# A change to a kernel

A Trainium2 kernel in raw Bass. Each change is traced through the code before it is run; then its result is given, and at the end why.

## The inputs

From the reference program:

~~~python
kernel_name = 'mk_vit_tower_cls_d1_tok_img512_r4_086c2f'
~~~

The reference program's inputs, by name, type and shape:

~~~text
x: float32 [64, 2, 104, 104]
cls_tok: float32 [1, 1, 128]
L0_tok_gamma: float32 [10, 104, 104]
L0_tok_beta: float32 [10, 104, 104]
L0_tok_W: float32 [128, 10, 8, 8]
L0_tok_b: float32 [128]
L0_attn_Wq: float32 [128, 128]
L0_attn_Wk: float32 [128, 128]
L0_attn_Wv: float32 [128, 128]
L0_attn_memory0: float32 [128, 128]
L0_ffn_W: float32 [7, 160, 160]
L0_ffn_b: float32 [7, 160]
~~~

## The kernel

This version passes the check below. Parts that the changes do not touch are left out, as marked.

~~~python
from contextlib import ExitStack
import concourse.bass as bass
from concourse import mybir
F32 = mybir.dt.float32
F32R = mybir.dt.float32r
ALU = mybir.AluOpType
ACT = mybir.ActivationFunctionType
AX = mybir.AxisListType
P = 128
B = 64
E = 128
S = 104
HALF = 4
N = S // (2 * HALF)
PATCHES = N * N
SHIFTS = 5
LR = 0.01
LN_EPS = 1e-5
TOK_EPS = 1e-7
PIXELS = 2 * SHIFTS * S * S
TILES = (PATCHES + 1) // 2
PER_GROUP = 4
# ... lines 23 to 29 stand in the diff
ROW_SLOTS = 4
ROW = (N + N + 1) * B
RING = 2 * N
G_SLOTS = 10
VALUE_SLOTS = 6
STATE_SLOTS = 4
H_SLOTS = 4
H2_SLOTS = 4
OUT_SLOTS = 3
PRODUCTS = 3
TERM_ROWS = PRODUCTS * TOKENS * 2
STAT_CHUNKS = [(0, 28), (28, 24), (52, 12), (64, 16), (80, 12), (92, 12)]
STATS = [(0, 4, "mid", 3), (100, 4, "mid", 3), (0, 4, "edge", 2), (100, 4, "edge", 2),
         (4, 48, "edge", 3), (52, 48, "edge", 3)] + [(4 * q, 4, "mid", 5) for q in range(1, 25)]
WQ, WK, WV, MEM, IDENT, SAME, BIAS, OWN = range(8)
def tokens_of(g):
    return range(TOKENS * g, min(TOKENS * g + TOKENS, PATCHES))
def tiles_of(g):
    return range(PER_GROUP * g, min(PER_GROUP * g + PER_GROUP, TILES))
def pieces(g):
    cuts, out = [tokens_of(g)[0], tokens_of(g)[-1] + 1], []
    cuts[1:1] = [t for t in tokens_of(g)[1:] if t % RING == 0]
    for a, z in zip(cuts, cuts[1:]):
        mid = a + (z - a + 1) // 2 if z - a > 4 else z
        out += [(a, mid - a)] + ([(mid, z - mid)] if mid < z else [])
# ... lines 55 to 78 stand in the diff
        def sb(name, shape, dtype=F32):
            return ctx.enter_context(nc.sbuf_tensor(name, shape, dtype))
        def pb(name):
            return ctx.enter_context(nc.psum_tensor(name, [P, 512], F32))
        def sem(name):
            return ctx.enter_context(nc.semaphore(name))
        images = sb("images", [P, S, S])
        rows = sb("rows", [P, ROW_SLOTS, 2 * N + 1, B])
        gam = sb("gam", [P, SHIFTS, PATCHES])
        bet = sb("bet", [P, SHIFTS, PATCHES])
        wt = sb("wt", [P, SHIFTS, E])
        small = sb("small", [P, 8, E])
        scaled = sb("scaled", [P, SHIFTS, RING, B])
        g_t = sb("g_t", [P, G_SLOTS, COLS])
        g_high = sb("g_high", [P, 2, COLS], F32R)
        g_low = sb("g_low", [P, 2, COLS], F32R)
        values = sb("values", [P, VALUE_SLOTS, 2, E])
        mixed = sb("mixed", [P, VALUE_SLOTS, 2, E])
        state = sb("state", [P, STATE_SLOTS, 2, E])
# ... lines 98 to 106 stand in the diff
        wq_c = sb("wq_c", [P, E])
        wk_c = sb("wk_c", [P, E])
        w_stats = sb("w_stats", [P, 2, 6])
        w_mv = sb("w_mv", [P, 2, 2])
# ... lines 111 to 119 stand in the diff
        cls_col = sb("cls_col", [P, 1])
        cls_t = sb("cls_t", [P, P])
        cls_h = sb("cls_h", [P, E])
        cls_h2 = sb("cls_h2", [P, E])
        cls_result = sb("cls_result", [P, E])
        ln1_stats = sb("ln1_stats", [P, TILES + 1, 6])
        ln1_mv = sb("ln1_mv", [P, TILES + 1, 2])
        ln1_var = sb("ln1_var", [P, TILES + 1])
        rho = sb("rho", [P, TILES + 1])
        ln2_stats = sb("ln2_stats", [P, TILES + 1, 6])
# ... lines 130 to 137 left out
        h2 = [spare[:, (H_SLOTS + i) * width:(H_SLOTS + i + 1) * width] for i in range(H2_SLOTS)]
        result = [spare[:, (H_SLOTS + H2_SLOTS + i) * width:(H_SLOTS + H2_SLOTS + i + 1) * width]
                  for i in range(OUT_SLOTS)]
        conv_ps = [pb("conv0"), pb("conv1")]
        turn_ps = pb("turn")
        vr_ps = pb("vr_ps")
# ... lines 144 to 149 stand in the diff
        weight_in = sem("weight_in")
        beta_in = sem("beta_in")
        first_offsets_in = sem("first_offsets_in")
        row_in = [sem(f"row_in{i}") for i in range(ROW_SLOTS)]
        images_in = [sem(f"images_in{i}") for i in range(len(STAT_CHUNKS))]
        terms_parked = sem("terms_parked")
        terms_in = sem("terms_in")
        mixed_in = [sem(f"mixed_in{i}") for i in range(VALUE_SLOTS)]
# ... lines 158 to 163 stand in the diff
        weight_means_ready = sem("weight_means_ready")
        centered = sem("centered")
        products_done = sem("products_done")
        w_vr_ready = sem("w_vr_ready")
        w_high_ready = sem("w_high_ready")
        w_low_ready = sem("w_low_ready")
        cls_t_ready = sem("cls_t_ready")
# ... lines 171 to 173 left out
        terms_zero = sem("terms_zero")
        stats_step = sem("stats_step")
        sums_ready = sem("sums_ready")
        image_sums_done = sem("image_sums_done")
        image_var_ready = sem("image_var_ready")
        image_power_ready = sem("image_power_ready")
        scale_parts_step = sem("scale_parts_step")
        scale_cols_zero = sem("scale_cols_zero")
        scale_cols_ready = sem("scale_cols_ready")
        scale_rows_done = sem("scale_rows_done")
        own_scales_ready = sem("own_scales_ready")
        scaled_first = sem("scaled_first")
# ... lines 186 to 198 left out
        rho_ready = sem("rho_ready")
        vr_done = sem("vr_done")
        vr_ready = sem("vr_ready")
        state_done = sem("state_done")
        state_ready = sem("state_ready")
        out_done = sem("out_done")
        h2_ready = sem("h2_ready")
        ln2_stats_ready = sem("ln2_stats_ready")
# ... lines 207 to 215 left out
        def wait_scaled(eng, s, a, n):
            last = (a + n - 1) // N
            if a // N == 0:
                eng.wait_ge(scaled_first, s + 1)
            if last > 0:
                eng.wait_ge(scaled_rows, SHIFTS * (last - 1) + s + 1)
        def wait_group(eng, g):
            if g < EARLY:
# ... lines 224 to 226 left out
        def tile_of(buf, slots, t):
            at = (t % PER_GROUP) * E
            return buf[t // PER_GROUP % slots][:, at:at + E]
        def scale_shift(eng, r, s):
            offsets = (r if s < 3 else r - 1) % ROW_SLOTS
            right = N + (s - 1) % 2
            window = rows[:, r % ROW_SLOTS, 0:N] if s == 0 else rows[:, offsets, right:right + N]
            gains = gam[:, s, r * N:r * N + N].unsqueeze(2).to_broadcast([P, N, B])
            at = r % 2 * N
            return eng.tensor_tensor(scaled[:, s, at:at + N], window, gains, ALU.mult)
        block = ctx.enter_context(nc.Block())
        @block.sync
        def _(sp):
            def load_row(r):
                if r >= ROW_SLOTS:
                    sp.wait_ge(scaled_rows, SHIFTS * (r - 3))
                sp.dma_start(rows[:, r % ROW_SLOTS], x_windows[:, r]).then_inc(row_in[r % ROW_SLOTS], 16)
            def load_images(i):
                row, count = STAT_CHUNKS[i]
                sp.dma_start(images[:, row:row + count], x_rows[:, row:row + count]).then_inc(images_in[i], 16)
            def mix(t):
                sp.wait_ge(vr_ready, tile_no(t))
                if t >= 0:
                    sp.dma_start(mixed[0:B, t % VALUE_SLOTS], values[0:B, t % VALUE_SLOTS]).then_inc(
                        mixed_in[t % VALUE_SLOTS], 16)
                if t + 1 < TILES:
                    after = (t + 1) % VALUE_SLOTS
                    sp.dma_start(mixed[B:P, after], values[B:P, t % VALUE_SLOTS]).then_inc(mixed_in[after], 16)
            def store(g):
                sp.wait_ge(result_ready, g + 1)
                count = len(tiles_of(g))
                block_of = result[g % OUT_SLOTS].rearrange("p (k e) -> p k e", e=E)
                for half in range(2 if count > 1 else 1):
# ... lines 260 to 271 stand in the diff
                load_images(i)
# ... lines 273 to 281 stand in the diff
                    next_row += 1
                if 0 <= t + PER_GROUP < TILES:
                    mix(t + PER_GROUP)
                if t % PER_GROUP == 0 and t // PER_GROUP >= 3:
                    g = t // PER_GROUP - 3
                    if g == 0:
                        sp.wait_ge(result_ready, 1)
                        sp.dma_start(out[:, 0], cls_result[B:P]).then_inc(cls_stored, 16)
                    store(g)
            for g in range((TILES + 1) // PER_GROUP - 2, GROUPS):
                store(g)
            for i in range(OUT_SLOTS):
                total = sum(16 * (2 if len(tiles_of(g)) > 1 else 1) for g in range(GROUPS) if g % OUT_SLOTS == i)
                sp.wait_ge(stored[i], total)
            sp.wait_ge(cls_stored, 16)
        @block.tensor
        def _(pe):
            def conv(item):
                g, s, a, n = item
# ... lines 301 to 303 left out
                at, first = (a - tokens_of(g)[0]) * B, s == 0 and a == tokens_of(g)[0]
                last = pe.matmul(conv_ps[g % 2][:, at:at + n * B], wt[:, s], scaled[:, s, a % RING:a % RING + n],
                                 start=first, stop=(g < EARLY and s == SHIFTS - 1), skip_group_check=True)
                if a + n == tokens_of(g)[-1] + 1:
                    last.then_inc(conv_step, 1)
                    if s == SHIFTS - 1 and g >= EARLY:
                        cols = len(tokens_of(g)) * B
                        pe.matmul(conv_ps[g % 2][:, 0:cols], terms[:, g], own_scales[:, 0:cols], start=False, stop=True,
                                  skip_group_check=True).then_inc(group_done, 1)
            def conv_shifts(g, a, z):
                for item in conv_items(g):
                    if a <= item[1] < z:
                        conv(item)
            def late_conv(t, half):
                share = [i for i, st in enumerate(ITEM_STEPS) if st == t]
                mid = (len(share) + 1) // 2
                for i in share[:mid] if half == 0 else share[mid:]:
                    conv(LATE_ITEMS[i])
            def early(g):
                if g > 0:
                    pe.wait_ge(g_whole, g)
                pe.matmul(terms_ps[:, 0:COLS], terms[:, g], own_scales[:], start=True, stop=True).then_inc(early_terms, 1)
            def turn(g):
# ... lines 327 to 329 left out
                for i in range(len(tiles_of(g))):
                    last = pe.transpose(turn_ps[:, i * E:i * E + E], g_t[:, g % G_SLOTS, i * E:i * E + E], small[:, IDENT])
                last.then_inc(turned, 1)
            def vr(t):
                g, at = t // PER_GROUP, (t % PER_GROUP) * E
                pe.wait_ge(low_ready, g + 1)
                pe.wait_ge(vr_ready, tile_no(t) - 1)
                for i, (x, w) in enumerate(((g_low, w_high), (g_high, w_low), (g_high, w_high))):
                    last = pe.matmul(vr_ps[:, 0:2 * E], x[:, g % 2, at:at + E], w[:], start=(i == 0), stop=(i == 2))
                last.then_inc(vr_done, 1)
            def update(t):
                pe.wait_ge(state_ready, tile_no(t) - 1)
                pe.wait_ge(mixed_in[t % VALUE_SLOTS], 32 * (t // VALUE_SLOTS + 1))
                last = pe.matmul(state_ps[:, 0:E], mixed[:, t % VALUE_SLOTS, 0], mixed[:, t % VALUE_SLOTS, 1],
                                 start=False, stop=False, skip_group_check=True)
                if t < TILES - 1:
                    last = pe.matmul(state_ps[:, E:2 * E], values[:, t % VALUE_SLOTS, 0], values[:, t % VALUE_SLOTS, 1],
                                     start=False, stop=False, skip_group_check=True)
                last.then_inc(state_done, 1)
            def read(t):
                pe.wait_ge(state_ready, tile_no(t))
                if t > 0:
                    pe.wait_ge(h2_ready, tile_no(t - 2))
                at = (t % PER_GROUP) * E
                pe.matmul(out_ps[t % 2][:, 0:2 * E], g_t[:, t // PER_GROUP % G_SLOTS, at:at + E],
                          state[:, t % STATE_SLOTS], start=True, stop=True).then_inc(out_done, 1)
            def step(t):
# ... lines 357 to 365 stand in the diff
                    early(g + LEAD + 1)
# ... lines 367 to 372 stand in the diff
            pe.matmul(out_ps[0][:, E:2 * E], center[:], small[:, WV], start=True, stop=True,
# ... lines 374 to 391 stand in the diff
                    for s in range(SHIFTS):
                        last = pe.matmul(ps[0:count, kind * E:kind * E + E], table[:, s, blk * P:blk * P + count],
                                         wt[:, s], start=(kind == 0 and s == 0), stop=(kind == 1 and s == SHIFTS - 1),
                                         skip_group_check=True)
                    if kind == 0:
# ... lines 397 to 417 stand in the diff
            early(0)
            for t in range(START, TILES):
                step(t)
        @block.scalar
        def _(act):
            def group_out(g):
                cols = len(tokens_of(g)) * B
                if g < EARLY:
                    act.wait_ge(conv_step, SHIFTS * (g + 1))
                else:
                    act.wait_ge(group_done, g - EARLY + 1)
                if g >= G_SLOTS:
                    act.wait_ge(out_done, tile_no(tiles_of(g - G_SLOTS)[-1]))
                act.copy(g_t[:, g % G_SLOTS, 0:cols], conv_ps[g % 2][:, 0:cols]).then_inc(g_ready, 1)
            def high(g):
                wait_group(act, g)
                if g >= 2:
                    act.wait_ge(vr_done, tile_no(tiles_of(g - 2)[-1]))
                cols = len(tiles_of(g)) * E
                act.copy(g_high[:, g % 2, 0:cols], g_t[:, g % G_SLOTS, 0:cols]).then_inc(high_ready, 1)
            def rows_out(g):
                act.wait_ge(turned, g + 1)
                if g >= H_SLOTS:
                    act.wait_ge(h2_ready, tile_no(tiles_of(g - H_SLOTS)[-1]))
                cols = len(tiles_of(g)) * E
                act.activation(h[g % H_SLOTS][:, 0:cols], turn_ps[:, 0:cols], ACT.Identity,
                               scale=moments[:, 4:5]).then_inc(h_ready, 1)
            def values_out(t):
                act.wait_ge(vr_done, tile_no(t))
                act.wait_ge(rho_ready, t // PER_GROUP + 2)
                act.activation(values[:, t % VALUE_SLOTS].rearrange("p a e -> p (a e)"), vr_ps[:, 0:2 * E], ACT.Identity,
                               scale=rho[:, t + 1:t + 2]).then_inc(vr_ready, 1)
            def state_out(t):
                act.wait_ge(state_done, tile_no(t))
                act.copy(state[:, t % STATE_SLOTS].rearrange("p a e -> p (a e)"),
                         state_ps[:, 0:2 * E]).then_inc(state_ready, 1)
            def finish(t):
# ... lines 455 to 458 left out
                last = act.activation(tile_of(result, OUT_SLOTS, t), tile_of(h2, H2_SLOTS, t), ACT.Identity,
                                      scale=ln2_gain[:, t + 1:t + 2], bias=ln2_shift[:, t + 1:t + 2])
                if t == tiles_of(g)[-1]:
                    last.then_inc(result_ready, 1)
            def finish_cls():
                act.wait_ge(ln2_affine_ready, 1)
                act.activation(cls_result[:], cls_h2[:], ACT.Identity, scale=ln2_gain[:, 0:1], bias=ln2_shift[:, 0:1])
            def step(t):
# ... lines 467 to 469 left out
                if i == 0 and g + LEAD < GROUPS:
# ... lines 471 to 475 left out
                if t >= 0 and i == 0 and g + LEAD < GROUPS:
                    rows_out(g + LEAD)
                if i == 1 and g >= 2:
                    for k in tiles_of(g - 2)[:2]:
                        finish(k)
                if i >= 2 and g >= 2:
                    finish(tiles_of(g - 2)[i])
                if t == 2 * PER_GROUP - 1:
                    finish_cls()
# ... lines 485 to 526 stand in the diff
                finish(k)
        @block.vector
        def _(dve):
            def whole(g):
                dve.wait_ge(early_terms, g + 1)
                dve.wait_ge(g_ready, g + 1)
                dve.tensor_tensor(g_t[:, g % G_SLOTS], terms_ps[:, 0:COLS], g_t[:, g % G_SLOTS],
                                  ALU.add).then_inc(g_whole, 1)
            def ln1_stats_of(g, tiles, last=False):
                dve.wait_ge(h_ready, g + 1)
                for t in tiles:
                    op = dve.bn_stats(ln1_stats[:, t + 1], tile_of(h, H_SLOTS, t))
# ... lines 539 to 545 left out
            def ln1_variance(g):
                a, z = tiles_of(g)[0] + 1, tiles_of(g)[-1] + 2
                dve.wait_ge(ln1_mv_ready, g + 2)
                dve.tensor_scalar(ln1_var[:, a:z], ln1_mv[:, a:z, 1], powers[:, 7:8], moments[:, 3:4], ALU.add,
                                  ALU.mult).then_inc(ln1_var_ready, 1)
            def add_out(t):
                dve.wait_ge(out_done, tile_no(t))
                if t % PER_GROUP == 0 and t // PER_GROUP >= H2_SLOTS:
                    dve.wait_ge(result_ready, t // PER_GROUP - H2_SLOTS + 1)
                for half in range(2):
                    a = half * B
                    last = dve.scalar_tensor_tensor(tile_of(h2, H2_SLOTS, t)[a:a + B],
                                                    out_ps[t % 2][a:a + B, half * E:half * E + E], rho[a:a + B, t + 1:t + 2],
                                                    tile_of(h, H_SLOTS, t)[a:a + B], ALU.mult, ALU.add)
                last.then_inc(h2_ready, 1)
# ... lines 561 to 566 stand in the diff
                for c in range(a, z):
                    last = dve.bn_aggr(ln2_mv[:, c], ln2_stats[:, c])
                last.then_inc(ln2_mv_ready, 1)
            def ln2_variance(g):
                a, z = ln2_cols(g)
                dve.wait_ge(ln2_mv_ready, g + 1)
                dve.tensor_scalar(ln2_var[:, a:z], ln2_mv[:, a:z, 1], LN_EPS, None, ALU.add).then_inc(ln2_var_ready, 1)
            def ln2_affine(g):
                a, z = ln2_cols(g)
                dve.wait_ge(ln2_rstd_ready, g + 1)
                dve.tensor_scalar(ln2_gain[:, a:z], ln2_rstd[:, a:z], 1.0, None, ALU.add)
                dve.scalar_tensor_tensor(ln2_shift[:, a:z], ln2_mv[:, a:z, 0], -1.0, ln2_rstd[:, a:z], ALU.mult,
                                         ALU.mult).then_inc(ln2_affine_ready, 1)
            def step(t):
                g, i = t // PER_GROUP, t % PER_GROUP
# ... lines 582 to 587 stand in the diff
                    ln2_stats_of(t - 2)
                if i == 1 and ahead < GROUPS:
                    ln1_stats_of(ahead, tiles_of(ahead)[:3], last=len(tiles_of(ahead)) == 1)
                if i == 1 and g >= 1:
                    ln2_moments(g - 1)
                    ln2_variance(g - 1)
                if i == 2 and ahead < GROUPS:
                    ln1_moments(ahead)
                    ln1_variance(ahead)
                if i == 2 and ahead + 1 < EARLY:
                    whole(ahead + 1)
                if i == 3 and g >= 1:
                    ln2_affine(g - 1)
            dve.memset(zeros[:], 0.0).then_inc(zeros_ready, 1)
            dve.memset(cls_t[:], 0.0).then_inc(cls_padded, 1)
            dve.memset(cls_h[0:B], 0.0)
# ... lines 604 to 610 stand in the diff
            dve.tensor_scalar(center[:], small[:, IDENT], -1.0 / E, None, ALU.add).then_inc(centered, 1)
# ... lines 612 to 636 stand in the diff
                    if row <= first + n - 1 < row + count:
                        part = images[:, first:first + n]
                        if cols == "mid":
                            part = part[:, :, HALF:S - HALF]
# ... lines 641 to 693 stand in the diff
            for t in range(START, TILES + 1):
                step(t)
            last = GROUPS - 1
            ln2_stats_of(TILES - 1)
            ln2_moments(last)
            ln2_variance(last)
# ... lines 700 to 702 left out
        def _(pool):
            def scale(r, s):
                if s == 0:
                    pool.wait_ge(row_in[r % ROW_SLOTS], 16 * (r // ROW_SLOTS + 1))
                if r >= 2:
                    pool.wait_ge(conv_step, SHIFTS * last_group_of_row(r - 2) + s + 1)
                scale_shift(pool, r, s).then_inc(scaled_rows, 1)
            def low(g):
                pool.wait_ge(high_ready, g + 1)
                cols = len(tiles_of(g)) * E
                pool.tensor_tensor(g_low[:, g % 2, 0:cols], g_t[:, g % G_SLOTS, 0:cols], g_high[:, g % 2, 0:cols],
                                   ALU.subtract).then_inc(low_ready, 1)
            def ln1_power(g):
                a, z = tiles_of(g)[0] + 1, tiles_of(g)[-1] + 2
                pool.wait_ge(ln1_var_ready, g + 2)
                pool.tensor_tensor(rho[:, a:z], ln1_var[:, a:z], powers[:, 0:z - a], ALU.pow).then_inc(rho_ready, 1)
            def ln2_power(g):
                a, z = ln2_cols(g)
                pool.wait_ge(ln2_var_ready, g + 1)
                pool.tensor_tensor(ln2_rstd[:, a:z], ln2_var[:, a:z], powers[:, 0:z - a],
                                   ALU.pow).then_inc(ln2_rstd_ready, 1)
            def step(t):
                g, i = t // PER_GROUP, t % PER_GROUP
                if i == 0 and g + LEAD < GROUPS:
# ... lines 727 to 729 left out
                if i == 3 and g + LEAD < GROUPS:
                    ln1_power(g + LEAD)
                for r, s, st in LATE_SCALES:
                    if st == t:
                        scale(r, s)
            pool.memset(powers[:, 0:6], -0.5)
            pool.memset(powers[:, 6:7], 0.5).then_inc(consts_ready, 1)
            for a, z in ((0, 2), (2, 4), (4, 6), (6, len(STATS))):
                _, n_rows, cols, w = STATS[a]
                count = n_rows * (S - 2 * HALF if cols == "mid" else 2 * HALF)
# ... lines 740 to 746 stand in the diff
            for r in range(1, EARLY_ROWS):
                for s in range(SHIFTS):
                    if r == EARLY_ROWS - 1 and s == 2:
                        pool.wait_ge(image_var_ready, 1)
                        pool.tensor_tensor(moments[:, 4:6], moments[:, 3:4].to_broadcast([P, 2]), powers[:, 5:7],
                                           ALU.pow).then_inc(image_power_ready, 1)
                    scale(r, s)
            for t in range(START, TILES + 1):
                step(t)
            ln2_power(GROUPS - 2)
            ln2_power(GROUPS - 1)
def kernel(x, cls_tok, L0_tok_gamma, L0_tok_beta, L0_tok_W, L0_tok_b, L0_attn_Wq, L0_attn_Wk, L0_attn_Wv,
# ... lines 759 to 768 left out
    offsets = np.zeros((P, N + 1, N + 1, B), np.float32)
    for a in range(2):
        for b in range(2):
            q, src = 32 * (2 * a + b), 32 * (2 * (1 - a) + (1 - b))
            offsets[q:q + 32, 1 - a:1 - a + N, 1 - b:1 - b + N] = patches[src:src + 32]
    smalls = np.zeros((P, 8, E), np.float32)
    smalls[:, WQ], smalls[:, WK] = np.asarray(L0_attn_Wq), np.asarray(L0_attn_Wk)
    smalls[:, WV], smalls[:, MEM] = np.asarray(L0_attn_Wv).T, np.asarray(L0_attn_memory0).T
    smalls[:, IDENT] = np.eye(P)
    smalls[:, SAME] = np.kron(np.eye(B), np.ones((2, 1)))[:, list(range(B)) * 2]
    smalls[0, BIAS] = np.asarray(L0_tok_b)
    smalls[0:TERM_ROWS, OWN, 0:TOKENS] = np.tile(np.repeat(np.eye(TOKENS), 2, axis=0), (PRODUCTS, 1))
    arrays = {
# ... lines 782 to 784 left out
        "gamma": windows(gamma.reshape(SHIFTS, 2, S, S)).reshape(P, SHIFTS, PATCHES),
        "beta": windows(beta.reshape(SHIFTS, 2, S, S)).reshape(P, SHIFTS, PATCHES),
        "weight": w.reshape(E, SHIFTS, 2, 2, HALF, 2, HALF).transpose(3, 5, 2, 4, 6, 1, 0).reshape(P, SHIFTS, E),
        "smalls": smalls,
# ... lines 789 to 795 left out
    args.append(nc.dram_tensor("out", (B, PATCHES + 1, E), F32, kind="ExternalOutput").ap())
    args.append(nc.dram_tensor("parked", (PATCHES, 2, 2, E), F32, kind="Internal").ap())
    tower(nc, *args)
    return run_bass_kernel_spmd(nc, [in_map], core_ids=[0]).results[0]["out"]
~~~

## The check

Each version is built for the chip and then run in the instruction-level simulator with its race detector on. The run must end, and the outputs must be finite and agree with the reference within bounds. A version can fail by a data race, a semaphore race, a deadlock, NaN or inf, wrong values, a read of memory that it has not written, or a refusal by the build. The simulator fills memory that was never written with NaN and refuses most reads of bytes that still belong to an earlier tile. The race detector takes semaphore waits and drains, with what follows from them, as order. Queue order serves between TensorE's matmuls and transposes, except in the row-tile case below; on another engine it does not order a compute instruction's write after an earlier compute instruction's read, whatever the distance. It also counts as data races, when nothing orders them, two engines on one PSUM bank and 32-partition quadrant, reads included; two matmuls from different row tiles of one tiling mode into one bank and quadrant; and two Pool instructions in which different Q7 cores both read or both write the same 16 partitions, the cores being counted from each operand's start partition. A wait on an engine's compute instruction covers its earlier compute instructions. Most reads of SBUF or PSUM bytes last written under another tensor's name are refused, padding included.

## Change 1, to the kernel above

~~~diff
--- before.py
+++ after.py
@@ -23,7 +23,8 @@
 GROUPS = (TILES + PER_GROUP - 1) // PER_GROUP
 TOKENS = 2 * PER_GROUP
 COLS = TOKENS * B
-EARLY = 7
+EARLY = 5
+EARLY_SHIFTS = 2
 LEAD = 2
 START = -LEAD * PER_GROUP
 CONV_END = 71
@@ -55,24 +56,25 @@
     return out
 def conv_items(g):
     return [(g, s, a, n) for s in range(SHIFTS) for a, n in pieces(g)]
-LATE_ITEMS = [item for g in range(EARLY, GROUPS) for item in conv_items(g)]
+LATE_ITEMS = [item for g in range(EARLY - 1, GROUPS) for item in conv_items(g) if g >= EARLY or item[1] >= EARLY_SHIFTS]
 LATE_COST = [n for _, _, _, n in LATE_ITEMS]
+FIRST = (6, 3, 2, 1, 1, 1, 1, 1)
 def late_item_step(i):
-    share = sum(LATE_COST[:i]) / sum(LATE_COST)
-    first = 0.14
-    if share < first:
-        return START + int(share / first * -START)
-    return int((share - first) / (1 - first) * CONV_END)
+    if i < sum(FIRST):
+        return START + next(k for k in range(len(FIRST)) if i < sum(FIRST[:k + 1]))
+    return int(sum(LATE_COST[sum(FIRST):i]) / sum(LATE_COST[sum(FIRST):]) * CONV_END)
 ITEM_STEPS = [late_item_step(i) for i in range(len(LATE_ITEMS))]
-GROUP_STEP = {g: max(st for (gi, _, _, _), st in zip(LATE_ITEMS, ITEM_STEPS) if gi == g) for g in range(EARLY, GROUPS)}
+GROUP_STEP = {g: max(st for (gi, _, _, _), st in zip(LATE_ITEMS, ITEM_STEPS) if gi == g) for g in range(EARLY - 1, GROUPS)}
 def last_group_of_row(r):
     return (N * r + N - 1) // TOKENS
+EARLY_ROWS = 4
+FIRST_SCALES = (-7, -5, -4, -3, -2)
 def scale_step(r, s):
+    if r == EARLY_ROWS:
+        return FIRST_SCALES[s]
     g = last_group_of_row(r - 2)
-    if g < EARLY:
-        return START
-    return 1 + max(st for (gi, si, _, _), st in zip(LATE_ITEMS, ITEM_STEPS) if gi == g and si == s)
-EARLY_ROWS = 5
+    steps = [st for (gi, si, _, _), st in zip(LATE_ITEMS, ITEM_STEPS) if gi == g and si == s]
+    return 1 + max(steps)
 LATE_SCALES = [(r, s, scale_step(r, s)) for r in range(EARLY_ROWS, N) for s in range(SHIFTS)]
 def tower(nc, x_rows, x_windows, first_offsets, gamma, beta, weight, smalls, cls_tok, out, parked):
     with ExitStack() as ctx:
@@ -98,9 +100,8 @@
         terms = sb("terms", [P, GROUPS, E], F32R)
         term_parts = sb("term_parts", [P, 2, 2, 2, E], F32R)
         own_scales = sb("own_scales", [P, COLS], F32R)
-        scale_high = sb("scale_high", [P, 2], F32R)
-        scale_low = sb("scale_low", [P, 2])
         scale_cols = sb("scale_cols", [P, P])
+        row_high = sb("row_high", [P, B], F32R)
         zeros = sb("zeros", [P, E])
         ones = sb("ones", [P, E])
         center = sb("center", [P, E])
@@ -111,9 +112,8 @@
         w_vr = sb("w_vr", [P, 2 * E])
         w_high = sb("w_high", [P, 2 * E], F32R)
         w_low = sb("w_low", [P, 2 * E], F32R)
-        stats = sb("stats", [P, 2 * len(STATS), 3])
         stat_w = sb("stat_w", [P, 2, 2 * len(STATS)])
-        stat_tmp = sb("stat_tmp", [P, 3, 2 * len(STATS)])
+        stat_tmp = sb("stat_tmp", [P, 2, 2 * len(STATS)])
         sums = sb("sums", [P, 2])
         moments = sb("moments", [P, 7])
         powers = sb("powers", [P, 8])
@@ -144,6 +144,8 @@
         state_ps = pb("state_ps")
         out_ps = [pb("out0"), pb("out1")]
         terms_ps = pb("terms_ps")
+        stats = out_ps[1][:, 0:6 * len(STATS)].rearrange("p (a b) -> p a b", b=3)
+        weighted = out_ps[1][:, 6 * len(STATS):8 * len(STATS)]
         small_in = sem("small_in")
         cls_in = sem("cls_in")
         gamma_in = sem("gamma_in")
@@ -158,6 +160,7 @@
         stored = [sem(f"stored{i}") for i in range(OUT_SLOTS)]
         cls_stored = sem("cls_stored")
         consts_ready = sem("consts_ready")
+        ones_ready = sem("ones_ready")
         zeros_ready = sem("zeros_ready")
         cls_padded = sem("cls_padded")
         weight_stats_done = sem("weight_stats_done")
@@ -260,12 +263,13 @@
                     sp.dma_start(out[:, bass.ds(1 + TOKENS * g + half, count, 2)],
                                  block_of[half * B:half * B + B, 0:count]).then_inc(stored[g % OUT_SLOTS], 16)
             sp.dma_start(gam[:], gamma).then_inc(gamma_in, 16)
+            load_row(0)
             sp.dma_start(rows[:, ROW_SLOTS - 1, N:2 * N + 1], first_offsets).then_inc(first_offsets_in, 16)
-            load_row(0)
             sp.dma_start(wt[:], weight).then_inc(weight_in, 16)
-            load_images(0)
+            sp.dma_start(small[:], smalls).then_inc(small_in, 16)
             load_row(1)
             sp.dma_start(bet[:], beta).then_inc(beta_in, 16)
+            load_images(0)
             load_images(1)
             load_row(2)
             for i in range(2, len(STAT_CHUNKS)):
@@ -273,9 +277,15 @@
             sp.wait_ge(scaled_first, SHIFTS)
             load_row(3)
             mix(-1)
-            for r in range(4, EARLY_ROWS):
-                load_row(r)
-            next_row = EARLY_ROWS
+            sp.wait_ge(terms_zero, 1)
+            sp.wait_ge(terms_parked, 32)
+            full = PATCHES // TOKENS
+            for prod, part in enumerate((0, 1, 0)):
+                at, src = prod * 2 * TOKENS, parked[0:full * TOKENS, :, part].rearrange("(g j) k e -> (j k) g e", j=TOKENS)
+                sp.dma_start(terms[at:at + 2 * TOKENS, 0:full].bitcast(F32), src).then_inc(terms_in, 16)
+                sp.dma_start(terms[at:at + 2, full].bitcast(F32), parked[full * TOKENS, :, part]).then_inc(terms_in, 16)
+            load_row(4)
+            next_row = 5
             for t in range(START, TILES + 2):
                 while next_row < N and (next_row - 3 < EARLY_ROWS or scale_step(next_row - 3, SHIFTS - 1) < t):
                     load_row(next_row)
@@ -357,9 +367,12 @@
                 g, i = t // PER_GROUP, t % PER_GROUP
                 if t >= 0:
                     update(t)
+                if t == START:
+                    late_conv(t, 0)
                 if i == 0 and g + LEAD < GROUPS:
                     turn(g + LEAD)
-                late_conv(t, 0)
+                if t > START:
+                    late_conv(t, 0)
                 if 0 <= t + PER_GROUP < TILES:
                     vr(t + PER_GROUP)
                 if i == 1 and g + LEAD + 1 < EARLY:
@@ -367,6 +380,8 @@
                 late_conv(t, 1)
                 if t >= 0:
                     read(t)
+            pe.wait_ge(weight_in, 16)
+            conv_shifts(0, 0, SHIFTS)
             pe.wait_ge(small_in, 16)
             pe.wait_ge(centered, 3)
             pe.matmul(out_ps[0][:, 0:E], wk_c[:], wq_c[:], start=True, stop=True, skip_group_check=True)
@@ -374,18 +389,9 @@
                       skip_group_check=True).then_inc(products_done, 1)
             pe.matmul(state_ps[:, 0:E], wq_c[:], small[:, MEM], start=True, stop=False, skip_group_check=True)
             pe.matmul(state_ps[:, E:2 * E], wq_c[:], small[:, MEM], start=False, stop=False, skip_group_check=True)
-            pe.wait_ge(weight_in, 16)
-            conv_shifts(0, 0, SHIFTS)
-            pe.wait_ge(cls_t_ready, 1)
-            pe.wait_ge(w_vr_ready, 2)
-            pe.matmul(vr_ps[:, 0:2 * E], cls_t[:], w_vr[:], start=True, stop=True).then_inc(vr_done, 1)
-            conv_shifts(1, 0, SHIFTS)
-            pe.wait_ge(vr_ready, 1)
-            pe.matmul(state_ps[:, E:2 * E], values[:, VALUE_SLOTS - 1, 0], values[:, VALUE_SLOTS - 1, 1], start=False,
-                      stop=False, skip_group_check=True).then_inc(state_done, 1)
             pe.wait_ge(gamma_in, 16)
             pe.wait_ge(beta_in, 16)
-            pe.wait_ge(consts_ready, 1)
+            pe.wait_ge(ones_ready, 1)
             for blk, ps in enumerate((turn_ps, terms_ps)):
                 count = P if blk == 0 else PATCHES - P
                 for kind, table in enumerate((bet, gam)):
@@ -397,21 +403,26 @@
                         pe.matmul(ps[0:count, 0:E], ones[:, 0:count], small[:, BIAS], start=False, stop=False,
                                   skip_group_check=True)
                 last.then_inc(tables_done, 1)
+            pe.wait_ge(cls_t_ready, 1)
+            pe.wait_ge(w_vr_ready, 2)
+            pe.matmul(vr_ps[:, 0:2 * E], cls_t[:], w_vr[:], start=True, stop=True).then_inc(vr_done, 1)
+            conv_shifts(1, 0, SHIFTS)
+            pe.wait_ge(vr_ready, 1)
+            pe.matmul(state_ps[:, E:2 * E], values[:, VALUE_SLOTS - 1, 0], values[:, VALUE_SLOTS - 1, 1], start=False,
+                      stop=False, skip_group_check=True).then_inc(state_done, 1)
             conv_shifts(2, 0, SHIFTS)
+            conv_shifts(3, 0, 3)
+            pe.wait_ge(sums_ready, 2)
+            pe.matmul(out_ps[0][:, 2 * E:2 * E + 2], small[:, SAME], sums[:], start=True,
+                      stop=True).then_inc(image_sums_done, 1)
+            conv_shifts(3, 3, SHIFTS)
+            pe.wait_ge(scale_cols_ready, 1)
+            pe.matmul(out_ps[0][:, 0:B], scale_cols[:], small[:, IDENT, 0:B], start=True,
+                      stop=True).then_inc(scale_rows_done, 1)
             pe.wait_ge(state_ready, 1)
             pe.matmul(out_ps[1][:, 0:E], cls_t[:], state[:, STATE_SLOTS - 1, 1], start=True,
                       stop=True).then_inc(out_done, 1)
-            for g in range(3, EARLY - 1):
-                conv_shifts(g, 0, SHIFTS)
-            conv_shifts(EARLY - 1, 0, 2)
-            pe.wait_ge(sums_ready, 2)
-            pe.matmul(out_ps[0][:, 2 * E:2 * E + 2], small[:, SAME], sums[:], start=True,
-                      stop=True).then_inc(image_sums_done, 1)
-            conv_shifts(EARLY - 1, 2, 4)
-            pe.wait_ge(scale_cols_ready, 2)
-            pe.matmul(out_ps[0][:, 0:B], scale_cols[:], small[:, IDENT, 0:B], start=True,
-                      stop=True).then_inc(scale_rows_done, 1)
-            conv_shifts(EARLY - 1, 4, SHIFTS)
+            conv_shifts(EARLY - 1, 0, EARLY_SHIFTS)
             pe.wait_ge(own_scales_ready, 1)
             pe.wait_ge(terms_in, 16 * 2 * PRODUCTS)
             pe.wait_ge(table_low_ready, 2)
@@ -485,42 +496,38 @@
                 for done, st in GROUP_STEP.items():
                     if st == t:
                         group_out(done)
-            act.dma_start(small[:], smalls).then_inc(small_in, 16)
             act.dma_start(cls_col[:], cls_tok.rearrange("(e o) -> e o", o=1)).then_inc(cls_in, 16)
             act.dma_start(cls_h[B:P], cls_tok.partition_broadcast(B)).then_inc(cls_in, 16)
             act.wait_ge(zeros_ready, 1)
             act.copy(terms[:], zeros[:].unsqueeze(1).to_broadcast([P, GROUPS, E])).then_inc(terms_zero, 1)
+            act.wait_ge(scale_cols_zero, 1)
+            group_out(0)
             act.wait_ge(products_done, 1)
             act.copy(w_vr[:, 0:E], out_ps[0][:, 0:E]).then_inc(w_vr_ready, 1)
             act.mul(w_vr[:, E:2 * E], out_ps[0][:, E:2 * E], LR).then_inc(w_vr_ready, 1)
             act.wait_ge(w_vr_ready, 2)
             act.copy(w_high[:], w_vr[:]).then_inc(w_high_ready, 1)
-            group_out(0)
-            act.wait_ge(vr_done, 1)
-            act.wait_ge(rho_ready, 1)
-            act.activation(values[:, VALUE_SLOTS - 1].rearrange("p a e -> p (a e)"), vr_ps[:, 0:2 * E], ACT.Identity,
-                           scale=rho[:, 0:1]).then_inc(vr_ready, 1)
-            group_out(1)
-            act.wait_ge(state_done, 1)
-            act.copy(state[:, STATE_SLOTS - 1, 1], state_ps[:, E:2 * E]).then_inc(state_ready, 1)
             for blk, ps in enumerate((turn_ps, terms_ps)):
                 count = P if blk == 0 else PATCHES - P
                 act.wait_ge(tables_done, blk + 1)
                 act.copy(term_parts[0:count, blk, :, 0],
                          ps[0:count, 0:2 * E].rearrange("p (k e) -> p k e", e=E)).then_inc(table_high_ready, 1)
+            act.wait_ge(vr_done, 1)
+            act.wait_ge(rho_ready, 1)
+            act.activation(values[:, VALUE_SLOTS - 1].rearrange("p a e -> p (a e)"), vr_ps[:, 0:2 * E], ACT.Identity,
+                           scale=rho[:, 0:1]).then_inc(vr_ready, 1)
             for blk in range(2):
                 count = P if blk == 0 else PATCHES - P
                 act.wait_ge(table_low_ready, blk + 1)
                 act.dma_start(parked[blk * P:blk * P + count], term_parts[0:count, blk].bitcast(F32)).then_inc(terms_parked, 16)
-            act.wait_ge(terms_zero, 1)
-            act.wait_ge(terms_parked, 32)
-            full = PATCHES // TOKENS
-            for prod, part in enumerate((0, 0, 1)):
-                at, src = prod * 2 * TOKENS, parked[0:full * TOKENS, :, part].rearrange("(g j) k e -> (j k) g e", j=TOKENS)
-                act.dma_start(terms[at:at + 2 * TOKENS, 0:full].bitcast(F32), src).then_inc(terms_in, 16)
-                act.dma_start(terms[at:at + 2, full].bitcast(F32), parked[full * TOKENS, :, part]).then_inc(terms_in, 16)
-            for g in range(2, EARLY):
-                group_out(g)
+            group_out(1)
+            act.wait_ge(state_done, 1)
+            act.copy(state[:, STATE_SLOTS - 1, 1], state_ps[:, E:2 * E]).then_inc(state_ready, 1)
+            group_out(2)
+            act.wait_ge(image_power_ready, 1)
+            act.copy(scale_cols[:, 0:TERM_ROWS].rearrange("p (r k) -> p r k", k=2),
+                     moments[:, 5:7].unsqueeze(1).to_broadcast([P, TERM_ROWS // 2, 2])).then_inc(scale_cols_ready, 1)
+            group_out(3)
             for t in range(START, TILES):
                 step(t)
             for k in range(tiles_of((TILES - 1) // PER_GROUP - 2)[0], TILES):
@@ -561,6 +568,13 @@
             def ln2_stats_of(t):
                 dve.wait_ge(h2_ready, tile_no(t))
                 dve.bn_stats(ln2_stats[:, t + 1], tile_of(h2, H2_SLOTS, t)).then_inc(ln2_stats_ready, 1)
+            def add_cls():
+                dve.wait_ge(out_done, 1)
+                dve.scalar_tensor_tensor(cls_h2[B:P], out_ps[1][B:P, 0:E], rho[B:P, 0:1], cls_h[B:P], ALU.mult,
+                                         ALU.add).then_inc(h2_ready, 1)
+            def cls_stats():
+                dve.wait_ge(h2_ready, 1)
+                dve.bn_stats(ln2_stats[:, 0], cls_h2[:]).then_inc(ln2_stats_ready, 1)
             def ln2_moments(g):
                 a, z = ln2_cols(g)
                 dve.wait_ge(ln2_stats_ready, z)
@@ -582,6 +596,10 @@
                 ahead = g + LEAD
                 if i == 2 and ahead < GROUPS and len(tiles_of(ahead)) > 1:
                     ln1_stats_of(ahead, tiles_of(ahead)[3:], last=True)
+                if t == -3:
+                    add_cls()
+                if t == -2:
+                    cls_stats()
                 if 0 < t <= TILES:
                     add_out(t - 1)
                 if 1 < t <= TILES:
@@ -604,7 +622,13 @@
             dve.memset(cls_h2[0:B], 0.0)
             dve.memset(scale_cols[:], 0.0).then_inc(scale_cols_zero, 1)
             dve.memset(ones[:], 1.0)
-            dve.memset(powers[:, 7:8], LN_EPS).then_inc(consts_ready, 1)
+            dve.memset(powers[:, 7:8], LN_EPS).then_inc(ones_ready, 1)
+            dve.wait_ge(gamma_in, 16)
+            dve.wait_ge(row_in[0], 16)
+            for s in range(SHIFTS):
+                if s == 3:
+                    dve.wait_ge(first_offsets_in, 16)
+                scale_shift(dve, 0, s).then_inc(scaled_first, 1)
             dve.wait_ge(small_in, 16)
             for i, w in enumerate((WQ, WK)):
                 dve.bn_stats(w_stats[:, i], small[:, w]).then_inc(weight_stats_done, 1)
@@ -612,25 +636,17 @@
             dve.wait_ge(weight_stats_done, 2)
             for i in range(2):
                 dve.bn_aggr(w_mv[:, i], w_stats[:, i]).then_inc(weight_means_ready, 1)
+            dve.wait_ge(weight_means_ready, 2)
+            for i, (w, dst) in enumerate(((WQ, wq_c), (WK, wk_c))):
+                dve.tensor_scalar(dst[:], small[:, w], w_mv[:, i, 0:1], None, ALU.subtract).then_inc(centered, 1)
             dve.wait_ge(cls_in, 32)
             dve.wait_ge(cls_padded, 1)
             dve.tensor_copy(cls_t[:, B:P], cls_col[:].to_broadcast([P, B])).then_inc(cls_t_ready, 1)
-            dve.wait_ge(weight_means_ready, 2)
-            for i, (w, dst) in enumerate(((WQ, wq_c), (WK, wk_c))):
-                dve.tensor_scalar(dst[:], small[:, w], w_mv[:, i, 0:1], None, ALU.subtract).then_inc(centered, 1)
             dve.bn_stats(ln1_stats[:, 0], cls_h[:]).then_inc(ln1_stats_ready, 1)
             dve.wait_ge(ln1_stats_ready, 1)
             dve.bn_aggr(ln1_mv[:, 0], ln1_stats[:, 0]).then_inc(ln1_mv_ready, 1)
             dve.wait_ge(ln1_mv_ready, 1)
             dve.tensor_scalar(ln1_var[:, 0:1], ln1_mv[:, 0, 1:2], LN_EPS, None, ALU.add).then_inc(ln1_var_ready, 1)
-            dve.wait_ge(gamma_in, 16)
-            dve.wait_ge(row_in[0], 16)
-            for s in range(SHIFTS):
-                if s == 3:
-                    dve.wait_ge(first_offsets_in, 16)
-                scale_shift(dve, 0, s).then_inc(scaled_first, 1)
-            dve.wait_ge(w_high_ready, 1)
-            dve.tensor_tensor(w_low[:], w_vr[:], w_high[:], ALU.subtract).then_inc(w_low_ready, 1)
             for i, (row, count) in enumerate(STAT_CHUNKS):
                 dve.wait_ge(images_in[i], 16)
                 for j, (first, n, cols, _) in enumerate(STATS):
@@ -641,53 +657,46 @@
                         else:
                             part = part.rearrange("p r (g q) -> p r g q", q=HALF)[:, :, 0:S // HALF:S // HALF - 1]
                         last_stats = dve.bn_stats(stats[:, 2 * j:2 * j + 2].rearrange("p a b -> p (a b)"), part)
-                if i == 2:
+                if i == 0:
+                    dve.wait_ge(w_high_ready, 1)
+                    dve.tensor_tensor(w_low[:], w_vr[:], w_high[:], ALU.subtract).then_inc(w_low_ready, 1)
+                if i == 1:
                     for blk, ps in enumerate((turn_ps, terms_ps)):
                         m = P if blk == 0 else PATCHES - P
                         dve.wait_ge(table_high_ready, blk + 1)
                         dve.tensor_tensor(term_parts[0:m, blk, :, 1], ps[0:m, 0:2 * E].rearrange("p (k e) -> p k e", e=E),
                                           term_parts[0:m, blk, :, 0], ALU.subtract).then_inc(table_low_ready, 1)
-                if i == 3:
-                    dve.wait_ge(out_done, 1)
-                    dve.scalar_tensor_tensor(cls_h2[B:P], out_ps[1][B:P, 0:E], rho[B:P, 0:1], cls_h[B:P], ALU.mult,
-                                             ALU.add).then_inc(h2_ready, 1)
             last_stats.then_inc(stats_step, 1)
-            dve.wait_ge(h2_ready, 1)
-            dve.bn_stats(ln2_stats[:, 0], cls_h2[:]).then_inc(ln2_stats_ready, 1)
             dve.wait_ge(stats_step, 1)
+            dve.wait_ge(consts_ready, 2)
             dve.tensor_tensor(stat_tmp[:, 0], stats[:, :, 1], stat_w[:, 0], ALU.mult)
-            dve.tensor_tensor(stat_tmp[:, 2], stats[:, :, 2], stat_w[:, 1], ALU.mult).then_inc(stats_step, 1)
+            dve.tensor_tensor(weighted, stats[:, :, 2], stat_w[:, 1], ALU.mult).then_inc(stats_step, 1)
             dve.wait_ge(stats_step, 2)
             dve.tensor_reduce(sums[:, 0:1], stat_tmp[:, 0], AX.X, ALU.add).then_inc(sums_ready, 1)
-            dve.tensor_tensor(stat_tmp[:, 1], stat_tmp[:, 0], stats[:, :, 1], ALU.mult).then_inc(stats_step, 1)
+            dve.tensor_tensor(stat_tmp[:, 1], stats[:, :, 1], stat_tmp[:, 0], ALU.mult).then_inc(stats_step, 1)
             dve.wait_ge(stats_step, 3)
-            dve.tensor_tensor(stat_tmp[:, 0], stat_tmp[:, 1], stat_tmp[:, 2], ALU.add).then_inc(stats_step, 1)
+            dve.tensor_tensor(stat_tmp[:, 0], weighted, stat_tmp[:, 1], ALU.add).then_inc(stats_step, 1)
             dve.wait_ge(stats_step, 4)
             dve.tensor_reduce(sums[:, 1:2], stat_tmp[:, 0], AX.X, ALU.add).then_inc(sums_ready, 1)
+            both = out_ps[0][:, 2 * E:2 * E + 2]
             dve.wait_ge(image_sums_done, 1)
-            dve.tensor_scalar(moments[:, 0:2], out_ps[0][:, 2 * E:2 * E + 2], 1.0 / PIXELS, None,
-                              ALU.mult).then_inc(stats_step, 1)
+            dve.tensor_scalar(moments[:, 0:1], both[:, 0:1], 1.0 / PIXELS ** 2, None, ALU.mult).then_inc(stats_step, 1)
+            dve.tensor_scalar(moments[:, 6:7], both[:, 0:1], -1.0 / PIXELS, None, ALU.mult).then_inc(stats_step, 1)
             dve.wait_ge(stats_step, 5)
-            dve.tensor_tensor(moments[:, 2:3], moments[:, 0:1], moments[:, 0:1], ALU.mult).then_inc(stats_step, 1)
-            dve.wait_ge(stats_step, 6)
-            dve.scalar_tensor_tensor(moments[:, 3:4], moments[:, 1:2], TOK_EPS, moments[:, 2:3], ALU.add,
+            dve.tensor_scalar(moments[:, 2:3], both[:, 0:1], moments[:, 0:1], TOK_EPS, ALU.mult,
+                              ALU.subtract).then_inc(stats_step, 1)
+            dve.wait_ge(stats_step, 7)
+            dve.scalar_tensor_tensor(moments[:, 3:4], both[:, 1:2], 1.0 / PIXELS, moments[:, 2:3], ALU.mult,
                                      ALU.subtract).then_inc(image_var_ready, 1)
-            dve.tensor_scalar(moments[:, 6:7], moments[:, 0:1], -1.0, None, ALU.mult).then_inc(stats_step, 1)
-            dve.wait_ge(image_power_ready, 1)
-            dve.wait_ge(stats_step, 7)
-            dve.tensor_copy(scale_high[:], moments[:, 5:7]).then_inc(scale_parts_step, 1)
+            scale_rows = out_ps[0][:, 0:B]
+            a, z = 4 * TOKENS, TERM_ROWS
+            dve.wait_ge(scale_rows_done, 1)
+            dve.tensor_copy(row_high[:], scale_rows).then_inc(scale_parts_step, 1)
             dve.wait_ge(scale_parts_step, 1)
-            dve.tensor_tensor(scale_low[:], moments[:, 5:7], scale_high[:], ALU.subtract).then_inc(scale_parts_step, 1)
-            by_row = scale_cols[:, 0:TERM_ROWS].rearrange("p (q j k) -> p q j k", q=PRODUCTS, k=2)
-            dve.wait_ge(scale_cols_zero, 1)
-            for first in (0, 2):
-                dve.tensor_copy(by_row[:, first], scale_high[:].unsqueeze(1).to_broadcast([P, TOKENS, 2]))
+            dve.tensor_tensor(scale_rows[a:z], scale_rows[a:z], row_high[a:z], ALU.subtract).then_inc(scale_parts_step, 1)
             dve.wait_ge(scale_parts_step, 2)
-            dve.tensor_copy(by_row[:, 1], scale_low[:].unsqueeze(1).to_broadcast([P, TOKENS, 2])).then_inc(
-                scale_cols_ready, 2)
-            dve.wait_ge(scale_rows_done, 1)
             dve.tensor_tensor(own_scales[:].rearrange("p (j b) -> p j b", b=B),
-                              out_ps[0][:, 0:B].unsqueeze(1).to_broadcast([P, TOKENS, B]),
+                              scale_rows.unsqueeze(1).to_broadcast([P, TOKENS, B]),
                               small[:, OWN, 0:TOKENS].unsqueeze(2).to_broadcast([P, TOKENS, B]),
                               ALU.mult).then_inc(own_scales_ready, 1)
             whole(0)
@@ -740,7 +749,7 @@
                 pool.memset(stat_w[:, 0, 2 * a:2 * z], float(w * count // 2))
                 last = pool.memset(stat_w[:, 1, 2 * a:2 * z], float(w))
             last.then_inc(consts_ready, 1)
-            pool.wait_ge(consts_ready, 3)
+            pool.wait_ge(consts_ready, 2)
             pool.wait_ge(ln1_var_ready, 1)
             pool.tensor_tensor(rho[:, 0:1], ln1_var[:, 0:1], powers[:, 0:1], ALU.pow).then_inc(rho_ready, 1)
             pool.wait_ge(gamma_in, 16)
~~~

### Trace

Step 1. Hunks in order:
- EARLY 7→5, EARLY_SHIFTS=2. Group 4 is split: shifts 0-1 in the prologue, 2-4 in LATE_ITEMS. FIRST and FIRST_SCALES are new, and EARLY_ROWS is 4.
- Buffers: scale_high, scale_low and SBUF stats go; row_high comes. `stats` and `weighted` live in bank out_ps[1]. ones_ready is new.
- sync: loads are reordered, small[:] moves here, and so do the terms gathers with parts (0,1,0).
- tensor: the prologue is reordered, and late_conv precedes turn at START.
- scalar: reordered; it writes scale_cols.
- vector: row 0 scaling is earlier, add_cls and cls_stats are at t=-3 and -2, with new moment arithmetic and an in-place PSUM subtract.
- pool: consts_ready wait 3→2.

Step 2. Do the late items tile the groups? N=13, PATCHES=169, TILES=85, GROUPS=22. Group 4 is tokens 32-39 with no multiple of 26 inside, so it has pieces (32,4),(36,4). Shifts 2-4 give 6 items, which is FIRST[0], all at t=-8. Group 5 (40-47) has 10 items, and the remaining FIRST entries 3+2+1+1+1+1+1 make 10, at -7..-1. Group 6 starts at t=0. The prologue runs `conv_shifts(EARLY - 1, 0, EARLY_SHIFTS)`, so every (g,s) runs once and conv_step still rises in order: 20 after group 3, 22 after the prologue, 25 after t=-8.

Step 3. Does group 4 keep its early route? stop is set for `g < EARLY and s == SHIFTS - 1`. GROUP_STEP[4]=-8, so scalar step -8 issues group_out(4), which waits conv_step 25. early(4) comes at t=5, whole(4) at t=6 with g_ready 5, and turn(4) at t=8. Groups 0..4 are each whole exactly once.

Step 4. Is `scaled` overwritten early? Row 2 replaces row 0 after conv_step 5+s+1, i.e. group 1 shift s. Row 3 replaces row 1 after 15+s+1, group 3. Row 4 (steps -7..-2) replaces row 2 after 20+s+1, group 4 shift s. Row 5 uses group 6, which is in LATE_ITEMS, so max() has entries. Row 6 starts at token 78 in group 9 and replaces row 4, whose last group is 8; 40 tokens per group at 605 tokens over 71 steps is about 4.7 steps, enough for the `1 + max` delay. Group 20 ends near step 70 and turn(20) is at 72.

Step 5. Is there a cycle in the prologue? Pool stops before scale(3,2) on image_var_ready. That needs image_sums_done, which the tensor engine issues after conv_shifts(3,0,3); this needs rows 1 and 2 only, and they are scaled before row 3. sums_ready needs the vector chunk loop, which waits on w_high_ready and table_high_ready. Scalar gives these after group_out(0), products_done and tables_done, all ahead of the sums_ready wait on the tensor queue. vr_done follows the tables on both queues. Scalar's wait for table_low_ready is met at chunk 1. group_out(1), state_done, group_out(2) and image_power_ready follow; conv_step 15 exists by then. No cycle.

Step 6. Sync now blocks in mid-stream: scaled_first 5, row 3, mix(-1), then terms_zero and terms_parked 32. All image chunks and rows 0-2 are issued before, and the parked DMAs need nothing issued later. load_row(4) waits scaled_rows 5. At START, load_row(5) and (6) wait 10 and 15; 15 needs row 3, which depends on group 3 and image_var_ready, neither on later sync work. load_row(7) at t=-1 waits 20; pool's row 4 needs conv_step 25 and row_in[0] at 32, both available.

Step 7. Can semaphores be met by mixed increments? consts_ready now has only pool's two increments, and both waits ask for 2. ones_ready has one. row_in[0] gets its second 16 only after sync waited scaled_first, behind vector's wait for 16. terms_parked and terms_in are waited only at full totals, 32 and 96. The two parked transfers and the six gathers therefore cannot pass early.

Step 8. out_ps[1] as the statistics store. len(STATS)=30: stats takes columns 0-179, weighted 180-239, inside 512. Outputs are fp32, and each tensor_tensor has one PSUM input (stats or weighted) and one SBUF input. The Trainium skill's PSUM page allows VectorE 4-byte writes and one PSUM tensor input per instruction. Every bn_stats cell is written before `dve.wait_ge(stats_step, 1)`. Does the tensor engine touch this bank meanwhile? Its first use is the cls matmul, behind `pe.wait_ge(sums_ready, 2)`, whose instruction follows every read of stats and weighted.

Step 9. stat_tmp[:, 0] is rewritten after reduce and multiply read it: stats_step 3 is on the multiply, and the reduce is earlier. stat_w is covered by consts_ready 2.

Step 10. Moments. The two tensor_scalars raise stats_step to 5 and 6, and wait 5 proves moments[0:1]. The third gives 7, and wait 7 proves moments[2:3]. Value: sum·sum/PIXELS² − eps, then sumsq/PIXELS minus that: variance + eps, as before. moments[6:7] is −mean and lies before image_var_ready, so the pool wait and image_power_ready carry it to scalar. moments[1:2] has no printed reader now.

Step 11. out_ps[0]. Scalar's reads of products end before w_high_ready, which vector waited before sums_ready, so the image_sums matmul is ordered. Vector's reads of `both` end with image_var_ready, then pool, scalar, scale_cols_ready, then the scale_rows matmul. The zero fill of scale_cols is ordered by scalar's scale_cols_zero wait. The next tensor write there, read(0), is behind own_scales_ready.

Step 12. Do products match? TERM_ROWS=48. Rows 0-31 keep the full scale, rounded when own_scales (F32R) is written; rows 32-47 become scale − row_high. Terms parts are high, low, high: high·high, low·high, high·low. These are the former three products with the last two exchanged. Partition 32 start is on a quadrant. The in-place write waits scale_parts_step 1, and the own_scales read waits 2. Rows 48+ are zero times zero, not NaN.

Step 13. cls path: out_done 1, add_cls gives h2_ready 1 before add_out(0) at t=1. read(1) reuses out_ps[1] only after h2_ready tile_no(-1), consistent with 1. rho column 0 reaches vector through rho_ready, vr_ready, state_ready, out_done. cls_stats waits h2_ready 1, and the old memset of cls_h2[0:B] lies under that too.

Step 14. Other moved reads: small is waited by tensor and vector; center through centered 3; cls_t through cls_t_ready. The ones memset is followed by ones_ready. first_offsets is waited at s==3, and row 3 overwrites its slot only after scaled_first 5. powers[7:8] reaches the later vector read through ones_ready, tables_done, table_high_ready. SBUF shrinks. Lines 301-303 and 327-329 are not shown, and nothing is rested on them beyond their evident slot waits.

Step 15. No fault was followed to a failure. The riskiest access is the sharing of out_ps[1] by vector statistics and the cls matmul, closed by `pe.wait_ge(sums_ready, 2)`. The in-place PSUM subtract is second, closed by the scale_parts_step waits. A pass is forecast, with residual risk in the unseen lines and the dense reordering.

Verdict before the run: it passes the check (chance of passing: 82 in 100).

### Result

The version passed the check. It also gave the right result on a Trainium2 chip.

## Why change 1 passed

A near version failed with a data race:

~~~text
RaceCondition: Single-core race (core 0)
READ(stat_w) without proper synchronization with prior op WRITE(stat_w) which is Pool instruction #7, but this READ is only synchronized with Pool instructions through #4.
Prior Instruction I-4014 :  PL Memset out=[dt.float32@stat_w_set:[[120, 128], [1, 4]]] mode=Const constant=1141899264 
Current Instruction I-3029 : DVE TensorTensor wait:S[stats_step]>=1 out=[dt.float32@stat_tmp_set:[[120, 128], [1, 60]]] in=[dt.float32@out1_set+1:[[512, 128], [3, 60]], dt.float32@stat_w_set:[[120, 128], [1, 60]]] op=AluOpType.mult 
~~~

From that version to this one:

~~~diff
--- before.py
+++ after.py
@@ -161,4 +161,5 @@
         cls_stored = sem("cls_stored")
         consts_ready = sem("consts_ready")
+        ones_ready = sem("ones_ready")
         zeros_ready = sem("zeros_ready")
         cls_padded = sem("cls_padded")
@@ -391,5 +392,5 @@
             pe.wait_ge(gamma_in, 16)
             pe.wait_ge(beta_in, 16)
-            pe.wait_ge(consts_ready, 1)
+            pe.wait_ge(ones_ready, 1)
             for blk, ps in enumerate((turn_ps, terms_ps)):
                 count = P if blk == 0 else PATCHES - P
@@ -622,5 +623,5 @@
             dve.memset(scale_cols[:], 0.0).then_inc(scale_cols_zero, 1)
             dve.memset(ones[:], 1.0)
-            dve.memset(powers[:, 7:8], LN_EPS).then_inc(consts_ready, 1)
+            dve.memset(powers[:, 7:8], LN_EPS).then_inc(ones_ready, 1)
             dve.wait_ge(gamma_in, 16)
             dve.wait_ge(row_in[0], 16)
@@ -668,4 +669,5 @@
             last_stats.then_inc(stats_step, 1)
             dve.wait_ge(stats_step, 1)
+            dve.wait_ge(consts_ready, 2)
             dve.tensor_tensor(stat_tmp[:, 0], stats[:, :, 1], stat_w[:, 0], ALU.mult)
             dve.tensor_tensor(weighted, stats[:, :, 2], stat_w[:, 1], ALU.mult).then_inc(stats_step, 1)
@@ -748,5 +750,5 @@
                 last = pool.memset(stat_w[:, 1, 2 * a:2 * z], float(w))
             last.then_inc(consts_ready, 1)
-            pool.wait_ge(consts_ready, 3)
+            pool.wait_ge(consts_ready, 2)
             pool.wait_ge(ln1_var_ready, 1)
             pool.tensor_tensor(rho[:, 0:1], ln1_var[:, 0:1], powers[:, 0:1], ALU.pow).then_inc(rho_ready, 1)
~~~

The easiest break is the first reader of `stat_w` on Vector. Before the change, the chunk loop's `dve.wait_ge(out_done, 1)` covered it indirectly. That increment came after `vr_ready`, which followed Pool's `rho` instruction, and Pool issued that only after `pool.wait_ge(consts_ready, 3)`. The change moves this wait into `add_cls` at t=-3, after the statistics, and it puts Scalar's table copies ahead of its `rho_ready` wait, so Vector's `table_high_ready` waits no longer cover `stat_w` either.

The near version's message names the pair: a Pool Memset of `stat_w` (I-4014) and the Vector multiply (I-3029), whose only printed wait is `stats_step` at 1, an increment from Vector itself. Its ordering reached Pool only through #4, while the write is #7. The printed constant is 576.0 over four columns. The memset for columns 8 to 11 has the same value and width, but the output prints no offset, which fits the first `stat_w` memset.

The passing version adds `dve.wait_ge(consts_ready, 2)` before the multiply. Its increment of `ones_ready` replaces Vector's own increment of `consts_ready`, so the value 2 needs both Pool increments, the second attached to the last `stat_w` memset. With Vector's increment still mixed in, 2 could have been reached without that memset (not run). By the check's rule, a wait on an engine's compute instruction covers its earlier compute instructions, so all eight memsets are ordered. The same split makes the tensor engine's wait for `ones` name the right writer.

The trace in hindsight. The forecast was right. Steps 7 and 9 decided it: `consts_ready` has only Pool's two increments, and "stat_w is covered by consts_ready 2". Step 13 traced the moved cls path, but no step said that its old position had been part of what ordered `stat_w`, and step 15 ranked `out_ps[1]` as the riskiest access instead. Step 13 relied on `tile_no`, whose definition is left out, and step 14 on slot waits in unseen lines. The pass settles the residual doubt about those lines for this check.

To carry over. When a wait is moved later in a prologue, list every write on other engines that it had ordered indirectly, and give each read left before it a wait whose count only the right writer can reach.
